# First hand-synchronised version of the whole block: expert-selected gated MLP, head-mixing convolution attention, LoRA projection and top-1 capacity-limited MoE, five engines in one raw block

A Trainium2 kernel in raw Bass, reviewed for correctness before it was run.

## The reference

~~~python
import numpy as np
import jax
import jax.numpy as jnp
def _softmax(x, axis=-1):
    return jax.nn.softmax(x, axis=axis)
def _gelu(x):
    return jax.nn.gelu(x, approximate=True)
def _silu(x):
    return jax.nn.silu(x)
def _sigmoid(x):
    return jax.nn.sigmoid(x)
def _layernorm(x, axis=-1, eps=1e-05):
    m = jnp.mean(x, axis=axis, keepdims=True)
    v = jnp.var(x, axis=axis, keepdims=True)
    return (x - m) / jnp.sqrt(v + eps)
def _scatter_add(tgt, idx, src, axis=0):
    return tgt.at[idx].add(src)
def _segment_sum(src, seg, n):
    return jax.ops.segment_sum(src, seg, n)
kernel_name = 'mk_adaln_attn_ffn_d1_seqx_r8_6bf23b'
def setup_inputs(seed: int=0):
    np.random.seed(seed)
    _w = jnp.asarray
    def _rec_inputs():
        import jax
        import jax.numpy as jnp
        _rk = jax.random.key(seed)
        x = -0.000125 + 0.9999 * jax.random.normal(jax.random.fold_in(_rk, 1), (2, 512, 128), jnp.float32)
        _lenS = 512 - jax.random.randint(jax.random.fold_in(_rk, 7), (2,), 0, max(1, 512 // 4) + 1, jnp.int32)
        _lenS2 = 512 - jax.random.randint(jax.random.fold_in(_rk, 8), (2,), 0, max(1, 512 // 4) + 1, jnp.int32)
        cond_8 = jax.random.uniform(jax.random.fold_in(_rk, 11), (2, 8), jnp.float32, 0.0, 0.983423)
        return (x, cond_8)
    x, cond_8 = _rec_inputs()
    def _L0_cond_setup():
        import jax, jax.numpy as jnp
        import numpy as np
        B, S, D = (16, 256, 128)
        E, H = (8, 256)
        key = jax.random.key(seed)
        ks = jax.random.split(key, 8)
        scale = 0.02
        x = jax.random.normal(ks[0], (B, S, D), dtype=jnp.float32)
        opcode_onehot = jax.random.uniform(ks[1], (B, E), dtype=jnp.float32)
        W_up = jax.random.normal(ks[2], (E, H, D), dtype=jnp.float32) * scale
        b_up = jnp.zeros((E, H), dtype=jnp.float32)
        W_gate = jax.random.normal(ks[3], (E, H, D), dtype=jnp.float32) * scale
        b_gate = jnp.zeros((E, H), dtype=jnp.float32)
        W_down = jax.random.normal(ks[4], (E, D, H), dtype=jnp.float32) * scale
        b_down = jnp.zeros((E, D), dtype=jnp.float32)
        return {'x': x, 'opcode_onehot': opcode_onehot, 'W_up': W_up, 'b_up': b_up, 'W_gate': W_gate, 'b_gate': b_gate, 'W_down': W_down, 'b_down': b_down}
    _L0_cond_all = _L0_cond_setup()
    _L0_cond_in = {k: v for k, v in _L0_cond_all.items() if k in ('W_up', 'b_up', 'W_gate', 'b_gate', 'W_down', 'b_down')}
    del _L0_cond_all
    def _L0_attn_setup():
        import jax, jax.numpy as jnp
        import numpy as np
        from jax import lax
        B, S, E, H, KS = (2, 256, 128, 16, 3)
        DH = E // H
        key = jax.random.key(seed)
        ks = jax.random.split(key, 11)
        s = 1.0 / np.sqrt(E)
        sc = 1.0 / np.sqrt(H * KS)
        return {'query': jax.random.normal(ks[0], (B, S, E), jnp.float32), 'Wq': jax.random.uniform(ks[1], (E, E), jnp.float32, -s, s), 'bq': jax.random.uniform(ks[2], (E,), jnp.float32, -s, s), 'Wk': jax.random.uniform(ks[3], (E, E), jnp.float32, -s, s), 'bk': jax.random.uniform(ks[4], (E,), jnp.float32, -s, s), 'Wv': jax.random.uniform(ks[5], (E, E), jnp.float32, -s, s), 'bv': jax.random.uniform(ks[6], (E,), jnp.float32, -s, s), 'Wo': jax.random.uniform(ks[7], (E, E), jnp.float32, -s, s), 'bo': jax.random.uniform(ks[8], (E,), jnp.float32, -s, s), 'conv_w': jax.random.uniform(ks[9], (H, H, KS), jnp.float32, -sc, sc), 'conv_b': jax.random.uniform(ks[10], (H,), jnp.float32, -sc, sc)}
    _L0_attn_all = _L0_attn_setup()
    _L0_attn_in = {k: v for k, v in _L0_attn_all.items() if k in ('Wq', 'bq', 'Wk', 'bk', 'Wv', 'bv', 'Wo', 'bo', 'conv_w', 'conv_b')}
    del _L0_attn_all
    def _L0_cond2_setup():
        import jax, jax.numpy as jnp
        import numpy as np
        R = 16
        ALPHA = 32.0
        SCALING = ALPHA / R
        key = jax.random.key(seed)
        ks = jax.random.split(key, 6)
        B, T, C, O, E = (16, 1500, 128, 128, 8)
        x = jax.random.normal(ks[0], (B, T, C), dtype=jnp.float32)
        w = jax.random.uniform(ks[1], (B, E), dtype=jnp.float32)
        W_base = jax.random.normal(ks[2], (O, C), dtype=jnp.float32) * 0.02
        b_base = jax.random.normal(ks[3], (O,), dtype=jnp.float32) * 0.02
        As = jax.random.normal(ks[4], (E, R, C), dtype=jnp.float32) * 0.02
        Bs = jax.random.normal(ks[5], (E, O, R), dtype=jnp.float32) * 0.02
        return {'x': x, 'w': w, 'W_base': W_base, 'b_base': b_base, 'As': As, 'Bs': Bs}
    _L0_cond2_all = _L0_cond2_setup()
    _L0_cond2_in = {k: v for k, v in _L0_cond2_all.items() if k in ('W_base', 'b_base', 'As', 'Bs')}
    del _L0_cond2_all
    def _L0_ffn_setup():
        import jax, jax.numpy as jnp
        import numpy as np
        key = jax.random.key(seed)
        ks = jax.random.split(key, 5)
        B, Sq, M, E, H = (4, 256, 128, 8, 512)
        x = jax.random.normal(ks[0], (B, Sq, M), dtype=jnp.float32)
        wg = jax.random.normal(ks[1], (M, E), dtype=jnp.float32) * (1.0 / np.sqrt(M))
        w1 = jax.random.normal(ks[2], (E, M, H), dtype=jnp.float32) * (1.0 / np.sqrt(M))
        b1 = jnp.zeros((E, H), dtype=jnp.float32)
        w2 = jax.random.normal(ks[3], (E, H, M), dtype=jnp.float32) * (1.0 / np.sqrt(H))
        b2 = jnp.zeros((E, M), dtype=jnp.float32)
        return {'x': x, 'wg': wg, 'w1': w1, 'b1': b1, 'w2': w2, 'b2': b2}
    _L0_ffn_all = _L0_ffn_setup()
    _L0_ffn_in = {k: v for k, v in _L0_ffn_all.items() if k in ('wg', 'w1', 'b1', 'w2', 'b2')}
    del _L0_ffn_all
    return {'x': x, 'cond_8': cond_8, 'L0_cond_W_up': _L0_cond_in['W_up'], 'L0_cond_b_up': _L0_cond_in['b_up'], 'L0_cond_W_gate': _L0_cond_in['W_gate'], 'L0_cond_b_gate': _L0_cond_in['b_gate'], 'L0_cond_W_down': _L0_cond_in['W_down'], 'L0_cond_b_down': _L0_cond_in['b_down'], 'L0_attn_Wq': _L0_attn_in['Wq'], 'L0_attn_bq': _L0_attn_in['bq'], 'L0_attn_Wk': _L0_attn_in['Wk'], 'L0_attn_bk': _L0_attn_in['bk'], 'L0_attn_Wv': _L0_attn_in['Wv'], 'L0_attn_bv': _L0_attn_in['bv'], 'L0_attn_Wo': _L0_attn_in['Wo'], 'L0_attn_bo': _L0_attn_in['bo'], 'L0_attn_conv_w': _L0_attn_in['conv_w'], 'L0_attn_conv_b': _L0_attn_in['conv_b'], 'L0_cond2_W_base': _L0_cond2_in['W_base'], 'L0_cond2_b_base': _L0_cond2_in['b_base'], 'L0_cond2_As': _L0_cond2_in['As'], 'L0_cond2_Bs': _L0_cond2_in['Bs'], 'L0_ffn_wg': _L0_ffn_in['wg'], 'L0_ffn_w1': _L0_ffn_in['w1'], 'L0_ffn_b1': _L0_ffn_in['b1'], 'L0_ffn_w2': _L0_ffn_in['w2'], 'L0_ffn_b2': _L0_ffn_in['b2']}
def reference(x, cond_8, L0_cond_W_up, L0_cond_b_up, L0_cond_W_gate, L0_cond_b_gate, L0_cond_W_down, L0_cond_b_down, L0_attn_Wq, L0_attn_bq, L0_attn_Wk, L0_attn_bk, L0_attn_Wv, L0_attn_bv, L0_attn_Wo, L0_attn_bo, L0_attn_conv_w, L0_attn_conv_b, L0_cond2_W_base, L0_cond2_b_base, L0_cond2_As, L0_cond2_Bs, L0_ffn_wg, L0_ffn_w1, L0_ffn_b1, L0_ffn_w2, L0_ffn_b2):
    import jax
    import jax.numpy as jnp
    def _L0_cond_ref(x, opcode_onehot, W_up, b_up, W_gate, b_gate, W_down, b_down):
        import jax, jax.numpy as jnp
        import numpy as np
        B, S, D = (16, 256, 128)
        E, H = (8, 256)
        expert = jnp.argmax(opcode_onehot, axis=-1)
        wu, bu = (W_up[expert], b_up[expert])
        wg, bg = (W_gate[expert], b_gate[expert])
        wd, bd = (W_down[expert], b_down[expert])
        up = jnp.einsum('bsd,bhd->bsh', x, wu) + bu[:, None, :]
        gate = jnp.einsum('bsd,bhd->bsh', x, wg) + bg[:, None, :]
        hidden = jax.nn.silu(up) * gate
        out = jnp.einsum('bsh,bdh->bsd', hidden, wd) + bd[:, None, :]
        return out
    def _L0_attn_ref(query, Wq, bq, Wk, bk, Wv, bv, Wo, bo, conv_w, conv_b):
        import jax, jax.numpy as jnp
        import numpy as np
        from jax import lax
        B, S, E, H, KS = (2, 256, 128, 16, 3)
        DH = E // H
        b, s, e = query.shape
        h, dh = (H, DH)
        Q = (query @ Wq.T + bq).reshape(b, s, h, dh).transpose(0, 2, 1, 3)
        K = (query @ Wk.T + bk).reshape(b, s, h, dh).transpose(0, 2, 1, 3)
        V = (query @ Wv.T + bv).reshape(b, s, h, dh).transpose(0, 2, 1, 3)
        scores = jnp.einsum('bhqd,bhkd->bhqk', Q, K) / np.sqrt(dh).astype(np.float32)
        x = scores.transpose(0, 2, 1, 3).reshape(b * s, h, s)
        x = lax.conv_general_dilated(x, conv_w, window_strides=(1,), padding=[(KS // 2, KS // 2)], dimension_numbers=('NCW', 'OIW', 'NCW'))
        x = x + conv_b[None, :, None]
        scores = x.reshape(b, s, h, s).transpose(0, 2, 1, 3)
        weights = jax.nn.softmax(scores, axis=-1)
        out = jnp.einsum('bhqk,bhkd->bqhd', weights, V).reshape(b, s, e)
        return out @ Wo.T + bo
    def _L0_cond2_ref(x, w, W_base, b_base, As, Bs):
        import jax, jax.numpy as jnp
        import numpy as np
        R = 16
        ALPHA = 32.0
        SCALING = ALPHA / R
        out = jnp.einsum('btc,oc->bto', x, W_base) + b_base
        h = jnp.einsum('btc,erc->bter', x, As)
        lora = jnp.einsum('bter,eor,be->bto', h, Bs, w)
        return out + lora * SCALING
    def _L0_ffn_ref(x, wg, w1, b1, w2, b2):
        import jax, jax.numpy as jnp
        import numpy as np
        B, Sq, M = x.shape
        E = wg.shape[1]
        S = B * Sq
        C = S // E
        xt = x.reshape(S, M)
        gates = jax.nn.softmax(xt @ wg, axis=-1)
        expert_idx = jnp.argmax(gates, axis=-1)
        mask1 = jax.nn.one_hot(expert_idx, E, dtype=xt.dtype)
        locations = jnp.cumsum(mask1, axis=0) - 1.0
        pos = jnp.sum(locations * mask1, axis=1).astype(jnp.int32)
        keep = (pos < C).astype(xt.dtype)
        gate_val = jnp.sum(gates * mask1, axis=1) * keep
        slot = expert_idx.astype(jnp.int32) * C + jnp.clip(pos, 0, C - 1)
        disp = jnp.zeros((E * C, M), dtype=xt.dtype).at[slot].add(xt * keep[:, None])
        disp = disp.reshape(E, C, M)
        h = jax.nn.relu(jnp.einsum('ecm,emh->ech', disp, w1) + b1[:, None, :])
        eo = jnp.einsum('ech,ehm->ecm', h, w2) + b2[:, None, :]
        out = eo.reshape(E * C, M)[slot] * gate_val[:, None]
        return out.reshape(B, Sq, M)
    x = x + _L0_attn_ref(_L0_cond_ref(x, cond_8, L0_cond_W_up, L0_cond_b_up, L0_cond_W_gate, L0_cond_b_gate, L0_cond_W_down, L0_cond_b_down), L0_attn_Wq, L0_attn_bq, L0_attn_Wk, L0_attn_bk, L0_attn_Wv, L0_attn_bv, L0_attn_Wo, L0_attn_bo, L0_attn_conv_w, L0_attn_conv_b)
    x = x + _L0_ffn_ref(_L0_cond2_ref(x, cond_8, L0_cond2_W_base, L0_cond2_b_base, L0_cond2_As, L0_cond2_Bs), L0_ffn_wg, L0_ffn_w1, L0_ffn_b1, L0_ffn_w2, L0_ffn_b2)
    return x
_drawn_inputs = setup_inputs
def setup_inputs(seed=0):
    import zlib
    import numpy as np
    out = dict(_drawn_inputs(seed))
    spreads = {'L0_cond_b_up': (0.0, 0.8),
     'L0_cond_b_gate': (0.0, 0.8),
     'L0_cond_b_down': (0.0, 0.1),
     'L0_ffn_b1': (0.0, 0.701),
     'L0_ffn_b2': (0.0, 0.481)}
    factors = {'L0_cond_W_up': 8.0,
     'L0_cond_W_gate': 8.0,
     'L0_cond_W_down': 8.0,
     'L0_attn_Wq': 8.0,
     'L0_attn_bq': 8.0,
     'L0_attn_Wk': 8.0,
     'L0_attn_bk': 200.0,
     'L0_attn_conv_w': 8.0,
     'L0_attn_conv_b': 64.0,
     'L0_cond2_b_base': 4.177,
     'L0_cond2_As': 2.959,
     'L0_cond2_Bs': 2.883,
     'L0_attn_bv': 2.744}
    for name, (base, spread) in spreads.items():
        noise = np.random.default_rng([zlib.crc32(name.encode()), seed]).standard_normal(out[name].shape)
        drawn = base * np.exp(spread * noise) if base else spread * noise
        out[name] = jnp.asarray(drawn.astype(out[name].dtype))
    for name, factor in factors.items():
        out[name] = (out[name] * factor).astype(out[name].dtype)
    return out
~~~

## The kernel

A first version; none has passed the check yet.

The kernel computes the whole layer in one launch on hand-placed SBUF and eight PSUM banks. The convolution over heads is folded into the keys, so each output head becomes one 128-deep product of Q with a tap-weighted K. That product is split into high and low f32r halves and taken in three matmuls.
A four-bank score ring running three tiles ahead keeps PE, ACT, DVE and Pool busy inside per-engine `Fori` loops. The MoE dispatches and combines with one-hot matmuls built from slot numbers, and the f32r high/low split keeps those nearly exact.

~~~python
import numpy as np
import concourse.bass as bass
from concourse import mybir
from contextlib import ExitStack
B, S, C = 2, 512, 128
H, DH, TAPS = 16, 8, 3
E, HE, HID = 8, 256, 512
T = B * S
NT = T // 128
QT = S // 128
G = 4
NG = H // G
U = G * QT
AHEAD = 3
CAP = T // E
VW = 32
NJ = HID // 128
BQ, BK, BO, BB, CW = 0, 1, 2, 3, 4
CB = CW + H * TAPS
B1 = CB + H
WG = B1 + E * NJ
LW = WG + E
BV = LW + B
NCOLS = BV + C
WU, WGT, WD, EB = 0, HE, 2 * HE, 2 * HE + 2 * C
EW = EB + 5
ID, TRI, IO8, IP, IOTA = 0, 128, 256, 264, 272
NCONST = IOTA + E * CAP
def build(nc, cond, wexp, xT, wqkvo, lora, cols, b2row, w1, w2, consts, out):
    f32, f32r = mybir.dt.float32, mybir.dt.float32r
    u32 = mybir.dt.uint32
    ALU, ACT, AX = mybir.AluOpType, mybir.ActivationFunctionType, mybir.AxisListType
    with ExitStack() as ctx:
        def sb(name, shape, dt=f32):
            return ctx.enter_context(nc.sbuf_tensor(name, shape, dt))
        def sem(name):
            return ctx.enter_context(nc.semaphore(name))
        banks = [ctx.enter_context(nc.psum_tensor(n, [128, 512], f32))
                 for n in ("sc0", "sc1", "sc2", "sc3", "tp0", "tp1", "pvbank", "misc")]
        SC, TP, PV, MISC = banks[0:4], banks[4:6], banks[6], banks[7]
        condS = sb("condS", [1, B * E])
        cmax = sb("cmax", [1, B * 8])
        cidx = sb("cidx", [1, B * 8], u32)
        we = sb("we", [128, B, EW])
        hb = sb("hb", [128, B, 2])
        xTs = sb("xTs", [128, T])
        wq = sb("wq", [128, 4, 128])
        lo_w = sb("lo_w", [128, 3, 128])
        bs = sb("bs", [128, B, 128])
        weff = sb("weff", [128, B, 128])
        col = sb("col", [128, NCOLS])
        b2s = sb("b2s", [1, E * C])
        w1s = sb("w1s", [128, E, HID])
        w2s = sb("w2s", [128, E, NJ, C])
        cst = sb("cst", [128, NCONST])
        ones = sb("ones", [128, 128])
        ident, tri = cst[:, ID:ID + 128], cst[:, TRI:TRI + 128]
        yT = sb("yT", [128, B, S])
        q32 = sb("q32", [128, S])
        Qh = sb("Qh", [128, B, S], f32r)
        Ql = sb("Ql", [128, B, S], f32r)
        Kp = sb("Kp", [128, B, S + 2])
        V = sb("V", [128, B, QT, H, DH])
        Vst = sb("Vst", [128, QT, G, VW])
        cwS = sb("cwS", [128, 2, TAPS])
        ta = sb("ta", [128, S])
        tc_ = sb("tc_", [128, S])
        td = sb("td", [128, S])
        kc = sb("kc", [128, S])
        Kh = sb("Kh", [128, 2, S], f32r)
        Kl = sb("Kl", [128, 2, S], f32r)
        nmax = sb("nmax", [128, 4])
        nbias = sb("nbias", [128, 4])
        Pb = sb("Pb", [128, 4, S])
        PT = sb("PT", [128, G, QT, S])
        RAW = sb("RAW", [128, NG, S])
        rec = sb("rec", [128, QT, H])
        O = sb("O", [128, QT, C])
        OT = sb("OT", [128, S])
        x1T = sb("x1T", [128, S])
        X1 = sb("X1", [128, NT, C])
        zT = sb("zT", [128, S])
        Zh = sb("Zh", [128, NT, C], f32r)
        Zl = sb("Zl", [128, NT, C], f32r)
        lg = sb("lg", [128, QT, E])
        es = sb("es", [128, QT, E])
        eq = sb("eq", [128, QT, E])
        mask = sb("mask", [128, NT, E])
        r1 = sb("r1", [128, 8, QT])
        slot = sb("slot", [128, NT])
        gval = sb("gval", [128, NT])
        diag = sb("diag", [128, QT, 128])
        SR = sb("SR", [128, T])
        D = sb("D", [128, NT, T], f32r)
        EOh, EOl = Zh, Zl
        flat = PT[:, :, :, :].rearrange("p g k s -> p (g k s)")
        Ub = [[flat[:, (4 * b + i) * 512:(4 * b + i + 1) * 512] for i in range(2)] for b in range(B)]
        Tb = [[flat[:, (4 * b + 2 + i) * 512:(4 * b + 3 + i) * 512] for i in range(2)] for b in range(B)]
        Sb_ = [[flat[:, 4096 + (4 * b + i) * 512:4096 + (4 * b + i + 1) * 512] for i in range(2)] for b in range(B)]
        Hb = [[flat[:, 4096 + (4 * b + 2 + i) * 512:4096 + (4 * b + 3 + i) * 512] for i in range(2)] for b in range(B)]
        DT = flat[:, 0:1024]
        HT = [flat[:, 1024 + 512 * i:1536 + 512 * i].rearrange("p (j s) -> p j s", j=NJ) for i in range(2)]
        CT = flat[:, 2048:3072]
        OUT = flat[:, 3072:4096].rearrange("p (t m) -> p t m", t=NT)
        names = """cond cmax cidx we0 we1 xt wq lora cols b2 w1 w2 cst outd
            hb bsc ones kpad vpad wefmm wefe
            mlp ut sm hm ymm yev qmm kmm vmm qev qhi qlo kev vev
            cw ac d kc hi lo sc nm nb ex tp evd eva vst pv raw
            otr rcp on o2t ote wo x1 xtr xte zmm zte ztr zhi zlo lgm nl nla esr nr msk cum rt
            slt dg srm sre disp0 dsp dtea dted hmm heva hevd eom eoh eol dt2 cmb ctea cted ftr fo""".split()
        s = {n: sem("s_" + n) for n in names}
        block = ctx.enter_context(nc.Block())
        @block.sync
        def _(sp):
            sp.dma_start(condS[:, :], cond).then_inc(s["cond"], 16)
            sp.dma_start(xTs[:, :], xT).then_inc(s["xt"], 16)
            sp.wait_ge(s["cidx"], B)
            for b in range(B):
                e = sp.value_load(cidx[0:1, 8 * b:8 * b + 1], min_val=0, max_val=E - 1)
                sp.dma_start(we[:, b:b + 1, :], wexp[bass.ds(e, 1), :, :].rearrange("e p n -> p e n"))\
                    .then_inc(s[f"we{b}"], 16)
            sp.dma_start(w1s[:, :, :], w1).then_inc(s["w1"], 16)
            sp.dma_start(w2s[:, :, :, :], w2).then_inc(s["w2"], 16)
            sp.dma_start(b2s[:, :], b2row).then_inc(s["b2"], 16)
            for t in range(NT):
                sp.wait_ge(s["fo"], t + 1)
                sp.dma_start(out[t * 128:(t + 1) * 128, :], OUT[:, t, :]).then_inc(s["outd"], 16)
            sp.wait_ge(s["outd"], 16 * NT)
        @block.gpsimd
        def _(pool):
            pool.memset(ones[:, :], 1.0).then_inc(s["ones"], 1)
            for b in range(B):
                pool.memset(Kp[:, b, 0:1], 0.0).then_inc(s["kpad"], 1)
                pool.memset(Kp[:, b, S + 1:S + 2], 0.0).then_inc(s["kpad"], 1)
            pool.memset(Vst[:, :, :, DH:DH + 1], 1.0).then_inc(s["vpad"], 1)
            pool.memset(Vst[:, :, :, DH + 1:VW], 0.0).then_inc(s["vpad"], 1)
            pool.wait_ge(s["cols"], 16)
            def fetch_taps(hd, o, n):
                src = col[:, CW + TAPS * o:CW + TAPS * (o + 1)] if isinstance(o, int) else \
                    col[:, bass.ds(CW + TAPS * o, TAPS)]
                pool.wait_ge(s["d"], hd)
                pool.tensor_copy(cwS[:, n, :], src).then_inc(s["cw"], 1)
            def low_half(hd, n):
                pool.wait_ge(s["cw"], hd + 2)
                pool.wait_ge(s["hi"], hd + 1)
                pool.tensor_tensor(Kl[:, n, :], kc[:, :], Kh[:, n, :].bitcast(f32), ALU.subtract)\
                    .then_inc(s["lo"], 1)
            def outer_taps(hd, b, n):
                pool.tensor_scalar(ta[:, :], Kp[:, b, 0:S], cwS[:, n, 0:1], 1.0, ALU.mult, ALU.mult)\
                    .then_inc(s["ac"], 1)
                pool.tensor_scalar(tc_[:, :], Kp[:, b, 2:S + 2], cwS[:, n, 2:3], 1.0, ALU.mult, ALU.mult)\
                    .then_inc(s["ac"], 1)
                pool.wait_ge(s["ac"], 2 * hd + 2)
                pool.wait_ge(s["kc"], hd)
                pool.tensor_tensor(td[:, :], ta[:, :], tc_[:, :], ALU.add).then_inc(s["d"], 1)
            pool.wait_ge(s["kpad"], 2 * B)
            pool.wait_ge(s["kev"], 1)
            fetch_taps(0, 0, 0)
            pool.wait_ge(s["cw"], 1)
            outer_taps(0, 0, 0)
            for hd in range(2):
                fetch_taps(hd + 1, hd + 1, (hd + 1) % 2)
                low_half(hd, hd)
                outer_taps(hd + 1, 0, (hd + 1) % 2)
            pool.wait_ge(s["kev"], 2)
            def group(b, g):
                for j in range(G):
                    hd = H * b + G * g + j
                    o = G * g + j + 3
                    over = isinstance(g, int) and o >= H
                    if isinstance(g, int) and hd + 3 >= B * H:
                        if hd + 2 < B * H:
                            pool.wait_ge(s["hi"], hd + 3)
                            pool.tensor_tensor(Kl[:, j % 2, :], kc[:, :], Kh[:, j % 2, :].bitcast(f32),
                                               ALU.subtract).then_inc(s["lo"], 1)
                        continue
                    fetch_taps(hd + 3, o - H if over else o, (j + 1) % 2)
                    low_half(hd + 2, j % 2)
                    outer_taps(hd + 3, b + 1 if over else b, (j + 1) % 2)
            for b in range(B):
                with pool.Fori(0, NG - 1) as g:
                    group(b, g)
                group(b, NG - 1)
        @block.scalar
        def _(act):
            act.dma_start(col[:, :], cols).then_inc(s["cols"], 16)
            act.dma_start(wq[:, :, :], wqkvo).then_inc(s["wq"], 16)
            act.dma_start(lo_w[:, :, :], lora).then_inc(s["lora"], 16)
            act.dma_start(cst[:, :], consts).then_inc(s["cst"], 16)
            def high_first(hd):
                act.wait_ge(s["kc"], hd + 1)
                act.activation(Kh[:, hd, :], kc[:, :], ACT.Copy).then_inc(s["hi"], 1)
            for b in range(B):
                act.wait_ge(s["hb"], b + 1)
                for i in range(2):
                    act.wait_ge(s["mlp"], 4 * b + i + 1)
                    act.activation(Ub[b][i], SC[i][:, :], ACT.Identity, bias=hb[:, b, i:i + 1], scale=0.5)\
                        .then_inc(s["ut"], 1)
                    act.activation(Tb[b][i], SC[i][:, :], ACT.Tanh, bias=hb[:, b, i:i + 1], scale=0.5)\
                        .then_inc(s["ut"], 1)
                if b == 1:
                    high_first(0)
                act.wait_ge(s["kmm"], b + 1)
                act.activation(Kp[:, b, 1:S + 1], PV[:, :], ACT.Identity, bias=col[:, BK:BK + 1])\
                    .then_inc(s["kev"], 1)
                act.wait_ge(s["qev"], b + 1)
                act.activation(Qh[:, b, :], q32[:, :], ACT.Copy).then_inc(s["qhi"], 1)
            high_first(1)
            def high_half(hd, n):
                act.wait_ge(s["kc"], hd + 1)
                act.wait_ge(s["sc"], QT * (hd - 1))
                act.activation(Kh[:, n, :], kc[:, :], ACT.Copy).then_inc(s["hi"], 1)
            def exp(n, k):
                act.wait_ge(s["nb"], n + 1)
                act.wait_ge(s["tp"], n - 3)
                act.activation(Pb[:, k, :], SC[k][:, :], ACT.Exp, bias=nbias[:, k:k + 1])\
                    .then_inc(s["ex"], 1)
            def stage_values(b, g):
                gi = NG * b + g
                act.wait_ge(s["pv"], gi)
                src = V[:, b, :, bass.ds(G * g, G), :] if not isinstance(g, int) else \
                    V[:, b, :, G * g:G * g + G, :]
                act.activation(Vst[:, :, :, 0:DH], src, ACT.Copy).then_inc(s["vst"], 1)
            def group(b, g):
                n0 = U * (NG * b + g)
                for u in range(U):
                    if not isinstance(g, int) or n0 + u + AHEAD < U * NG * B:
                        exp(n0 + u + AHEAD, (u + AHEAD) % 4)
                    if u % 2 == 1:
                        act.wait_ge(s["tp"], n0 + u + 1)
                        act.wait_ge(s["pv"], NG * b + g)
                        act.activation(PT[:, u // QT, :, (u % QT) * 128:(u % QT + 1) * 128],
                                       TP[1][:, :].rearrange("p (k q) -> p k q", k=QT), ACT.Copy)\
                            .then_inc(s["eva"], 1)
                    hd = H * b + G * g + u // QT
                    if u % QT == 1 and (not isinstance(g, int) or hd + 2 < B * H):
                        high_half(hd + 2, (u // QT) % 2)
                    if u == 2:
                        stage_values(b, g)
            act.wait_ge(s["vev"], B)
            act.wait_ge(s["vpad"], 2)
            for k in range(AHEAD):
                act.wait_ge(s["nb"], k + 1)
                act.activation(Pb[:, k, :], SC[k][:, :], ACT.Exp, bias=nbias[:, k:k + 1])\
                    .then_inc(s["ex"], 1)
            def after(b):
                act.wait_ge(s["o2t"], b + 1)
                act.activation(OT[:, :], MISC[:, :], ACT.Copy).then_inc(s["ote"], 1)
                act.wait_ge(s["xtr"], b + 1)
                act.activation(X1[:, QT * b:QT * (b + 1), :], MISC[:, :].rearrange("p (t m) -> p t m", t=QT),
                               ACT.Copy).then_inc(s["xte"], 1)
                act.wait_ge(s["ztr"], b + 1)
                act.activation(Zh[:, QT * b:QT * (b + 1), :], MISC[:, :].rearrange("p (t m) -> p t m", t=QT),
                               ACT.Copy).then_inc(s["zhi"], 1)
                act.wait_ge(s["nl"], b + 1)
                act.activation(es[:, :, :], lg[:, :, :], ACT.Exp).then_inc(s["nla"], 1)
                act.wait_ge(s["srm"], b + 1)
                act.activation(SR[:, S * b:S * (b + 1)], MISC[:, :], ACT.Copy).then_inc(s["sre"], 1)
            for b in range(B):
                with act.Fori(0, NG - 1) as g:
                    group(b, g)
                group(b, NG - 1)
                after(b)
            act.wait_ge(s["dsp"], 1)
            act.activation(DT[:, 0:512], SC[0][:, :], ACT.Copy).then_inc(s["dtea"], 1)
            for e in range(E):
                if e % 2 == 0:
                    act.wait_ge(s["hmm"], e + 1)
                    if e >= 2:
                        act.wait_ge(s["eom"], e - 1)
                    for j in range(NJ):
                        act.activation(HT[0][:, j, :], SC[2][:, j * 128:(j + 1) * 128], ACT.Relu,
                                       bias=col[:, B1 + NJ * e + j:B1 + NJ * e + j + 1]).then_inc(s["heva"], 1)
                act.wait_ge(s["eom"], e + 1)
                act.activation(EOh[:, e, :], TP[e % 2][:, 0:C], ACT.Copy).then_inc(s["eoh"], 1)
            act.wait_ge(s["cmb"], 1)
            act.activation(CT[:, 0:512], PV[:, :], ACT.Copy).then_inc(s["ctea"], 1)
        @block.vector
        def _(dve):
            dve.wait_ge(s["cond"], 16)
            for b in range(B):
                dve.max(cmax[:, 8 * b:8 * b + 8], condS[:, E * b:E * b + E]).then_inc(s["cmax"], 1)
            for b in range(B):
                dve.wait_ge(s["cmax"], b + 1)
                dve.max_index(cidx[:, 8 * b:8 * b + 8], cmax[:, 8 * b:8 * b + 8],
                              condS[:, E * b:E * b + E]).then_inc(s["cidx"], 1)
            dve.wait_ge(s["lora"], 16)
            dve.wait_ge(s["cols"], 16)
            for b in range(B):
                dve.tensor_scalar(bs[:, b, :], lo_w[:, 1, :], col[:, LW + b:LW + b + 1], 2.0,
                                  ALU.mult, ALU.mult).then_inc(s["bsc"], 1)
            for b in range(B):
                dve.wait_ge(s[f"we{b}"], 16)
                dve.tensor_scalar(hb[:, b, :], we[:, b, EB:EB + 2], 0.5, None, ALU.mult).then_inc(s["hb"], 1)
            for b in range(B):
                dve.wait_ge(s["wefmm"], b + 1)
                dve.tensor_tensor(weff[:, b, :], MISC[:, 0:C], lo_w[:, 2, :], ALU.add).then_inc(s["wefe"], 1)
            def middle_tap(hd, b, o):
                at = CW + TAPS * o + 1
                w = col[:, at:at + 1] if isinstance(o, int) else col[:, bass.ds(at, 1)]
                dve.wait_ge(s["d"], hd + 1)
                dve.wait_ge(s["lo"], hd)
                dve.scalar_tensor_tensor(kc[:, :], Kp[:, b, 1:S + 1], w, td[:, :], ALU.mult, ALU.add)\
                    .then_inc(s["kc"], 1)
            for b in range(B):
                for i in range(2):
                    dve.wait_ge(s["ut"], 4 * b + 2 * i + 2)
                    dve.scalar_tensor_tensor(Sb_[b][i], Tb[b][i], 1.0, Ub[b][i], ALU.add, ALU.mult)\
                        .then_inc(s["sm"], 1)
                if b == 1:
                    middle_tap(0, 0, 0)
                for i in range(2):
                    dve.wait_ge(s["sm"], 2 * b + i + 1)
                    dve.wait_ge(s["mlp"], 4 * b + 3 + i)
                    dve.scalar_tensor_tensor(Hb[b][i], SC[2 + i][:, :], we[:, b, EB + 2 + i:EB + 3 + i],
                                             Sb_[b][i], ALU.add, ALU.mult).then_inc(s["hm"], 1)
                dve.wait_ge(s["ymm"], b + 1)
                dve.tensor_scalar(yT[:, b, :], TP[0][:, :], we[:, b, EB + 4:EB + 5], None, ALU.add)\
                    .then_inc(s["yev"], 1)
                dve.wait_ge(s["qmm"], b + 1)
                if b:
                    dve.wait_ge(s["qhi"], b)
                    dve.wait_ge(s["qlo"], b)
                dve.tensor_scalar(q32[:, :], TP[1][:, :], col[:, BQ:BQ + 1], float(DH) ** -0.5,
                                  ALU.add, ALU.mult).then_inc(s["qev"], 1)
                dve.wait_ge(s["vmm"], b + 1)
                bv = col[:, BV:BV + C].rearrange("p (h d) -> p h d", d=DH)
                for k in range(QT):
                    v = dve.tensor_tensor(V[:, b, k, :, :], MISC[:, k * 128:(k + 1) * 128]
                                          .rearrange("p (h d) -> p h d", d=DH), bv, ALU.add)
                v.then_inc(s["vev"], 1)
                dve.wait_ge(s["qhi"], b + 1)
                dve.tensor_tensor(Ql[:, b, :], q32[:, :], Qh[:, b, :].bitcast(f32), ALU.subtract)\
                    .then_inc(s["qlo"], 1)
            def maximum(n, k):
                dve.wait_ge(s["sc"], n + 1)
                dve.tensor_reduce(nmax[:, k:k + 1], SC[k][:, :], AX.X, ALU.max, negate=True)\
                    .then_inc(s["nm"], 1)
            def shift(n, k, o):
                cb = col[:, CB + o:CB + o + 1] if isinstance(o, int) else col[:, bass.ds(CB + o, 1)]
                dve.wait_ge(s["nm"], n + 1)
                dve.tensor_scalar(nbias[:, k:k + 1], nmax[:, k:k + 1], cb, cb, ALU.subtract, ALU.add)\
                    .then_inc(s["nb"], 1)
            def group(b, g):
                n0 = U * (NG * b + g)
                for u in range(U):
                    m = u + AHEAD
                    go = not isinstance(g, int) or n0 + m < U * NG * B
                    over = isinstance(g, int) and G * g + m // QT >= H
                    if go:
                        maximum(n0 + m, m % 4)
                    if u % 2 == 0:
                        dve.wait_ge(s["tp"], n0 + u + 1)
                        dve.wait_ge(s["pv"], NG * b + g)
                        dve.tensor_copy(PT[:, u // QT, :, (u % QT) * 128:(u % QT + 1) * 128],
                                        TP[0][:, :].rearrange("p (k q) -> p k q", k=QT))\
                            .then_inc(s["evd"], 1)
                    if go:
                        shift(n0 + m, m % 4, G * g + m // QT - (H if over else 0))
                    hd = H * b + G * g + u // QT
                    if u % QT == 0 and (not isinstance(g, int) or hd + 2 < B * H):
                        nxt = isinstance(g, int) and G * g + u // QT + 2 >= H
                        middle_tap(hd + 2, b + 1 if nxt else b, G * g + u // QT + 2 - (H if nxt else 0))
                dve.wait_ge(s["pv"], NG * b + g + 1)
                dst = RAW[:, bass.ds(g, 1), :] if not isinstance(g, int) else RAW[:, g:g + 1, :]
                dve.tensor_copy(dst, PV[:, :].rearrange("p (a q) -> p a q", a=1)).then_inc(s["raw"], 1)
            middle_tap(1, 0, 1)
            for k in range(AHEAD):
                maximum(k, k)
                shift(k, k, 0)
            def after(b):
                tiles = slice(QT * b, QT * (b + 1))
                for q in range(QT):
                    dve.wait_ge(s["otr"], QT * b + q + 1)
                    t = MISC[:, :].rearrange("p (h w) -> p h w", w=VW)
                    if b:
                        dve.wait_ge(s["o2t"], b)
                    dve.reciprocal(rec[:, q, :], t[:, :, DH]).then_inc(s["rcp"], 1)
                    dve.wait_ge(s["rcp"], QT * b + q + 1)
                    r = rec[:, q, :].rearrange("p (h a) -> p h a", a=1)
                    dve.tensor_tensor(O[:, q, :].rearrange("p (h d) -> p h d", d=DH), t[:, :, 0:DH],
                                      r.broadcast_to([128, H, DH]), ALU.mult).then_inc(s["on"], 1)
                dve.wait_ge(s["wo"], b + 1)
                dve.scalar_tensor_tensor(x1T[:, :], MISC[:, :], col[:, BO:BO + 1], xTs[:, S * b:S * (b + 1)],
                                         ALU.add, ALU.add).then_inc(s["x1"], 1)
                dve.wait_ge(s["zmm"], b + 1)
                dve.tensor_scalar(zT[:, :], MISC[:, :], col[:, BB:BB + 1], None, ALU.add).then_inc(s["zte"], 1)
                dve.wait_ge(s["zhi"], b + 1)
                dve.tensor_tensor(Zl[:, tiles, :], MISC[:, :].rearrange("p (t m) -> p t m", t=QT),
                                  Zh[:, tiles, :].bitcast(f32), ALU.subtract).then_inc(s["zlo"], 1)
                n = [0]
                def step(ins):
                    n[0] += 1
                    ins.then_inc(s["nr"], 1)
                    dve.wait_ge(s["nr"], 14 * b + n[0])
                def over_experts(a):
                    return a.rearrange("p (t a) -> p t a", a=1).broadcast_to([128, QT, E])
                io8 = cst[:, IO8:IO8 + E].rearrange("p (a e) -> p a e", a=1).broadcast_to([128, QT, E])
                lmax, ssum, rs, gmax, idx, pos, keep, s1 = (r1[:, i, :] for i in range(8))
                L = MISC[:, 0:QT * E].rearrange("p (t e) -> p t e", e=E)
                dve.wait_ge(s["lgm"], b + 1)
                step(dve.tensor_reduce(lmax, L, AX.X, ALU.max))
                dve.tensor_tensor(lg[:, :, :], L, over_experts(lmax), ALU.subtract).then_inc(s["nl"], 1)
                dve.wait_ge(s["nla"], b + 1)
                step(dve.tensor_reduce(ssum, es[:, :, :], AX.X, ALU.add))
                step(dve.reciprocal(rs, ssum))
                step(dve.tensor_tensor(es[:, :, :], es[:, :, :], over_experts(rs), ALU.mult))
                step(dve.tensor_reduce(gmax, es[:, :, :], AX.X, ALU.max))
                step(dve.tensor_tensor(eq[:, :, :], es[:, :, :], over_experts(gmax), ALU.is_equal))
                step(dve.scalar_tensor_tensor(eq[:, :, :], eq[:, :, :], -float(E), io8, ALU.mult, ALU.add))
                step(dve.tensor_reduce(idx, eq[:, :, :], AX.X, ALU.min))
                step(dve.tensor_scalar(s1, idx, float(E), None, ALU.add))
                dve.tensor_tensor(mask[:, tiles, :], io8, over_experts(s1), ALU.is_equal).then_inc(s["msk"], 1)
                dve.wait_ge(s["cum"], b + 1)
                cum = MISC[:, 64:64 + QT * E].rearrange("p (t e) -> p t e", e=E)
                step(dve.tensor_tensor(eq[:, :, :], cum, mask[:, tiles, :], ALU.mult))
                step(dve.tensor_reduce(pos, eq[:, :, :], AX.X, ALU.add))
                step(dve.tensor_scalar(keep, pos, float(CAP), None, ALU.is_le))
                dve.tensor_tensor(gval[:, tiles], gmax, keep, ALU.mult).then_inc(s["rt"], 1)
                step(dve.scalar_tensor_tensor(s1, idx, float(CAP), pos, ALU.mult, ALU.add))
                step(dve.tensor_tensor(s1, s1, keep, ALU.mult))
                dve.tensor_scalar(slot[:, tiles], s1, -1.0, None, ALU.add).then_inc(s["slt"], 1)
                dve.wait_ge(s["slt"], b + 1)
                if b:
                    dve.wait_ge(s["srm"], b)
                for q in range(QT):
                    dve.tensor_scalar(diag[:, q, :], ident, slot[:, QT * b + q:QT * b + q + 1], None, ALU.mult)\
                        .then_inc(s["dg"], 1)
                for q in range(QT):
                    t = QT * b + q
                    dve.tensor_scalar(D[:, t, :], cst[:, IOTA:IOTA + T], slot[:, t:t + 1], None, ALU.is_equal)\
                        .then_inc(s["disp0"], 1)
            for b in range(B):
                with dve.Fori(0, NG - 1) as g:
                    group(b, g)
                group(b, NG - 1)
                if b == 0:
                    dve.wait_ge(s["cst"], 16)
                after(b)
            dve.wait_ge(s["dsp"], 2)
            dve.tensor_copy(DT[:, 512:1024], SC[1][:, :]).then_inc(s["dted"], 1)
            dve.wait_ge(s["sre"], B)
            def spread(e):
                dve.tensor_scalar(D[:, e, :], SR[:, :], cst[:, IP + e:IP + e + 1], None, ALU.is_equal)\
                    .then_inc(s["dt2"], 1)
            for e in range(E):
                if e % 2 == 1:
                    dve.wait_ge(s["hmm"], e + 1)
                    if e >= 3:
                        dve.wait_ge(s["eom"], e - 1)
                    for j in range(NJ):
                        dve.tensor_scalar(HT[1][:, j, :], SC[3][:, j * 128:(j + 1) * 128],
                                          col[:, B1 + NJ * e + j:B1 + NJ * e + j + 1], 0.0, ALU.add, ALU.max)\
                            .then_inc(s["hevd"], 1)
                spread(e)
                dve.wait_ge(s["eoh"], e + 1)
                dve.tensor_tensor(EOl[:, e, :], TP[e % 2][:, 0:C], EOh[:, e, :].bitcast(f32), ALU.subtract)\
                    .then_inc(s["eol"], 1)
            dve.wait_ge(s["cmb"], 2)
            dve.tensor_copy(CT[:, 512:1024], MISC[:, :]).then_inc(s["cted"], 1)
            for t in range(NT):
                dve.wait_ge(s["ftr"], t // QT + 1)
                bank = SC[t // QT]
                dve.scalar_tensor_tensor(OUT[:, t, :], bank[:, (t % QT) * 128:(t % QT + 1) * 128],
                                         gval[:, t:t + 1], X1[:, t, :], ALU.mult, ALU.add).then_inc(s["fo"], 1)
        @block.tensor
        def _(pe):
            pe.wait_ge(s["lora"], 16)
            for b in range(B):
                pe.wait_ge(s["bsc"], b + 1)
                if b:
                    pe.wait_ge(s["wefe"], b)
                pe.matmul(MISC[:, 0:C], lo_w[:, 0, :], bs[:, b, :], start=True, stop=True).then_inc(s["wefmm"], 1)
            pe.wait_ge(s["xt"], 16)
            pe.wait_ge(s["wq"], 16)
            for b in range(B):
                x = xTs[:, S * b:S * (b + 1)]
                pe.wait_ge(s[f"we{b}"], 16)
                for i in range(4):
                    if b:
                        if i < 2:
                            pe.wait_ge(s["ut"], 4 * (b - 1) + 2 * i + 2)
                        else:
                            pe.wait_ge(s["hm"], 2 * (b - 1) + i - 1)
                    pe.matmul(SC[i][:, :], we[:, b, i * 128:(i + 1) * 128], x, start=True, stop=True)\
                        .then_inc(s["mlp"], 1)
                if b:
                    pe.wait_ge(s["yev"], b)
                for i in range(2):
                    pe.wait_ge(s["hm"], 2 * b + i + 1)
                    mm = pe.matmul(TP[0][:, :], we[:, b, WD + i * C:WD + (i + 1) * C], Hb[b][i],
                                   start=(i == 0), stop=(i == 1))
                mm.then_inc(s["ymm"], 1)
                pe.wait_ge(s["yev"], b + 1)
                if b:
                    pe.wait_ge(s["kev"], b)
                pe.matmul(PV[:, :], wq[:, 1, :], yT[:, b, :], start=True, stop=True).then_inc(s["kmm"], 1)
                if b:
                    pe.wait_ge(s["qev"], b)
                pe.matmul(TP[1][:, :], wq[:, 0, :], yT[:, b, :], start=True, stop=True).then_inc(s["qmm"], 1)
                if b == 0:
                    pe.wait_ge(s["wefe"], B)
                else:
                    pe.wait_ge(s["vev"], b)
                for k in range(QT):
                    mm = pe.matmul(MISC[:, k * 128:(k + 1) * 128], yT[:, b, k * 128:(k + 1) * 128], wq[:, 2, :],
                                   start=True, stop=True)
                mm.then_inc(s["vmm"], 1)
            def scores(n, hd, b, u):
                k, q = u % 4, u % QT
                qh, ql = Qh[:, b, q * 128:(q + 1) * 128], Ql[:, b, q * 128:(q + 1) * 128]
                h2 = (u // QT) % 2
                if q == 0:
                    pe.wait_ge(s["hi"], hd + 1)
                    pe.wait_ge(s["lo"], hd + 1)
                pe.wait_ge(s["ex"], n - 3)
                pe.matmul(SC[k][:, :], ql, Kh[:, h2, :], start=True, stop=False)
                pe.matmul(SC[k][:, :], qh, Kl[:, h2, :], start=False, stop=False)
                pe.matmul(SC[k][:, :], qh, Kh[:, h2, :], start=False, stop=True).then_inc(s["sc"], 1)
            def group(b, g):
                gi = NG * b + g
                n0 = U * gi
                for u in range(U):
                    m = u + AHEAD
                    if not isinstance(g, int) or n0 + m < U * NG * B:
                        over = isinstance(g, int) and g == NG - 1 and m >= U
                        scores(n0 + m, H * b + G * g + m // QT, b + 1 if over else b, m)
                    pe.wait_ge(s["ex"], n0 + u + 1)
                    if u % 2 == 0:
                        pe.wait_ge(s["evd"], (U // 2) * gi + u // 2)
                    else:
                        pe.wait_ge(s["eva"], (U // 2) * gi + u // 2)
                    for k in range(QT):
                        mm = pe.transpose(TP[u % 2][:, k * 128:(k + 1) * 128],
                                          Pb[:, u % 4, k * 128:(k + 1) * 128], ident)
                    mm.then_inc(s["tp"], 1)
                pe.wait_ge(s["evd"], (U // 2) * gi + U // 2)
                pe.wait_ge(s["eva"], (U // 2) * gi + U // 2)
                pe.wait_ge(s["vst"], gi + 1)
                pe.wait_ge(s["raw"], gi)
                for k in range(QT):
                    for j in range(G):
                        mm = pe.matmul(PV[32 * j:32 * j + VW, :], Vst[:, k, j, :], PT[:, j, k, :],
                                       start=(k == 0), stop=(k == QT - 1))
                mm.then_inc(s["pv"], 1)
            def after(b):
                pe.wait_ge(s["raw"], NG * (b + 1))
                for q in range(QT):
                    if q or b:
                        pe.wait_ge(s["on"] if q else s["sre"], QT * b + q if q else b)
                    for g in range(NG):
                        mm = pe.transpose(MISC[:, g * 128:(g + 1) * 128], RAW[:, g, q * 128:(q + 1) * 128], ident)
                    mm.then_inc(s["otr"], 1)
                pe.wait_ge(s["on"], QT * (b + 1))
                for q in range(QT):
                    mm = pe.transpose(MISC[:, q * 128:(q + 1) * 128], O[:, q, :], ident)
                mm.then_inc(s["o2t"], 1)
                pe.wait_ge(s["ote"], b + 1)
                pe.matmul(MISC[:, :], wq[:, 3, :], OT[:, :], start=True, stop=True).then_inc(s["wo"], 1)
                pe.wait_ge(s["x1"], b + 1)
                for q in range(QT):
                    mm = pe.transpose(MISC[:, q * 128:(q + 1) * 128], x1T[:, q * 128:(q + 1) * 128], ident)
                mm.then_inc(s["xtr"], 1)
                pe.wait_ge(s["xte"], b + 1)
                pe.matmul(MISC[:, :], weff[:, b, :], x1T[:, :], start=True, stop=True).then_inc(s["zmm"], 1)
                pe.wait_ge(s["zte"], b + 1)
                for q in range(QT):
                    mm = pe.transpose(MISC[:, q * 128:(q + 1) * 128], zT[:, q * 128:(q + 1) * 128], ident)
                mm.then_inc(s["ztr"], 1)
                pe.wait_ge(s["zlo"], b + 1)
                for q in range(QT):
                    mm = pe.matmul(MISC[:, q * E:(q + 1) * E], zT[:, q * 128:(q + 1) * 128], col[:, WG:WG + E],
                                   start=True, stop=True)
                mm.then_inc(s["lgm"], 1)
                pe.wait_ge(s["msk"], b + 1)
                for q in range(QT):
                    t = QT * b + q
                    for p in range(t + 1):
                        mm = pe.matmul(MISC[:, 64 + q * E:64 + (q + 1) * E], ones[:, :] if p < t else tri,
                                       mask[:, p, :], start=(p == 0), stop=(p == t))
                mm.then_inc(s["cum"], 1)
                pe.wait_ge(s["dg"], QT * (b + 1))
                pe.matmul(MISC[:, :], ones[:, :], diag[:, :, :], start=True, stop=True).then_inc(s["srm"], 1)
            pe.wait_ge(s["cst"], 16)
            pe.wait_ge(s["ones"], 1)
            pe.wait_ge(s["hm"], 2 * B)
            for k in range(AHEAD):
                if k == 0:
                    pe.wait_ge(s["qhi"], B)
                    pe.wait_ge(s["qlo"], B)
                qh, ql = Qh[:, 0, k * 128:(k + 1) * 128], Ql[:, 0, k * 128:(k + 1) * 128]
                if k == 0:
                    pe.wait_ge(s["hi"], 1)
                    pe.wait_ge(s["lo"], 1)
                pe.matmul(SC[k][:, :], ql, Kh[:, 0, :], start=True, stop=False)
                pe.matmul(SC[k][:, :], qh, Kl[:, 0, :], start=False, stop=False)
                pe.matmul(SC[k][:, :], qh, Kh[:, 0, :], start=False, stop=True).then_inc(s["sc"], 1)
            for b in range(B):
                with pe.Fori(0, NG - 1) as g:
                    group(b, g)
                group(b, NG - 1)
                after(b)
            for h in range(2):
                for t in range(NT):
                    if h == 0:
                        pe.wait_ge(s["disp0"], t + 1)
                    pe.matmul(SC[h][:, :], Zl[:, t, :], D[:, t, 512 * h:512 * (h + 1)],
                              start=(t == 0), stop=False)
                    mm = pe.matmul(SC[h][:, :], Zh[:, t, :], D[:, t, 512 * h:512 * (h + 1)],
                                   start=False, stop=(t == NT - 1))
                mm.then_inc(s["dsp"], 1)
            def up(e):
                pe.wait_ge(s["dtea"], 1)
                pe.wait_ge(s["dted"], 1)
                if e >= 2:
                    pe.wait_ge(s[("heva", "hevd")[e % 2]], NJ * (e // 2))
                for j in range(NJ):
                    mm = pe.matmul(SC[2 + e % 2][:, j * 128:(j + 1) * 128], w1s[:, e, j * 128:(j + 1) * 128],
                                   DT[:, e * CAP:(e + 1) * CAP], start=True, stop=True)
                mm.then_inc(s["hmm"], 1)
            def down(e):
                pe.wait_ge(s[("heva", "hevd")[e % 2]], NJ * (e // 2 + 1))
                if e >= 2:
                    pe.wait_ge(s["eol"], e - 1)
                bank = TP[e % 2][:, 0:C]
                pe.matmul(bank, ones[0:1, :], b2s[0:1, e * C:(e + 1) * C], start=True, stop=False)
                for j in range(NJ):
                    mm = pe.matmul(bank, HT[e % 2][:, j, :], w2s[:, e, j, :], start=False, stop=(j == NJ - 1))
                mm.then_inc(s["eom"], 1)
            def combine(e):
                pe.wait_ge(s["eol"], e + 1)
                pe.wait_ge(s["dt2"], e + 1)
                for h, bank in enumerate((PV, MISC)):
                    pe.matmul(bank[:, :], EOl[:, e, :], D[:, e, 512 * h:512 * (h + 1)], start=(e == 0), stop=False)
                    mm = pe.matmul(bank[:, :], EOh[:, e, :], D[:, e, 512 * h:512 * (h + 1)],
                                   start=False, stop=(e == E - 1))
                    if e == E - 1:
                        mm.then_inc(s["cmb"], 1)
            pe.wait_ge(s["w1"], 16)
            pe.wait_ge(s["w2"], 16)
            pe.wait_ge(s["b2"], 16)
            pe.wait_ge(s["sre"], B)
            up(0)
            for e in range(E):
                if e + 1 < E:
                    up(e + 1)
                down(e)
                if e:
                    combine(e - 1)
            combine(E - 1)
            for h in range(2):
                pe.wait_ge(s[("ctea", "cted")[h]], 1)
                for q in range(QT):
                    t = QT * h + q
                    mm = pe.transpose(SC[h][:, q * 128:(q + 1) * 128], CT[:, t * 128:(t + 1) * 128], ident)
                mm.then_inc(s["ftr"], 1)
def kernel(**a):
    import concourse.bacc as bacc
    from concourse.bass_utils import run_bass_kernel_spmd
    a = {k: np.asarray(v) for k, v in a.items()}
    f = np.float32
    p = "L0_cond_"
    parts = [a[p + "W_up"].transpose(0, 2, 1), a[p + "W_gate"].transpose(0, 2, 1),
             a[p + "W_down"].transpose(0, 2, 1).reshape(E, 2, 128, C).transpose(0, 2, 1, 3).reshape(E, 128, 2 * C),
             a[p + "b_up"].reshape(E, 2, 128).transpose(0, 2, 1),
             a[p + "b_gate"].reshape(E, 2, 128).transpose(0, 2, 1),
             a[p + "b_down"].reshape(E, C, 1)]
    q = "L0_attn_"
    cols = [a[q + "bq"].reshape(C, 1), a[q + "bk"].reshape(C, 1), a[q + "bo"].reshape(C, 1),
            a["L0_cond2_b_base"].reshape(C, 1),
            np.repeat(a[q + "conv_w"].transpose(1, 0, 2), DH, axis=0).reshape(C, H * TAPS),
            np.repeat(a[q + "conv_b"].reshape(1, H), 128, axis=0),
            a["L0_ffn_b1"].reshape(E * NJ, 128).T, a["L0_ffn_wg"],
            np.repeat(a["cond_8"], 16, axis=1).T, np.repeat(a[q + "bv"].reshape(1, C), 128, axis=0)]
    lane = np.arange(128)
    consts = np.concatenate([
        np.eye(128), lane[:, None] <= lane[None, :],
        np.repeat((np.arange(E) + E)[None], 128, axis=0),
        lane[:, None] + CAP * np.arange(E)[None],
        np.repeat(np.arange(E * CAP)[None], 128, axis=0)], axis=1).astype(f)
    arrays = {
        "cond": a["cond_8"].reshape(1, B * E),
        "wexp": np.concatenate(parts, axis=2),
        "xT": a["x"].reshape(T, C).T,
        "wqkvo": np.stack([a[q + n].T for n in ("Wq", "Wk", "Wv", "Wo")], axis=1),
        "lora": np.stack([a["L0_cond2_As"].reshape(128, C),
                          a["L0_cond2_Bs"].transpose(0, 2, 1).reshape(128, C), a["L0_cond2_W_base"].T], axis=1),
        "cols": np.concatenate(cols, axis=1),
        "b2row": a["L0_ffn_b2"].reshape(1, E * C),
        "w1": a["L0_ffn_w1"].transpose(1, 0, 2),
        "w2": a["L0_ffn_w2"].reshape(E, NJ, 128, C).transpose(2, 0, 1, 3),
        "consts": consts,
    }
    arrays = {"in_" + k: np.ascontiguousarray(v) for k, v in arrays.items()}
    nc = bacc.Bacc("TRN2", target_bir_lowering=False, num_devices=1)
    args = [nc.dram_tensor(k, v.shape, mybir.dt.from_np(v.dtype), kind="ExternalInput").ap()
            for k, v in arrays.items()]
    out = nc.dram_tensor("out", (T, C), mybir.dt.float32, kind="ExternalOutput").ap()
    build(nc, *args, out)
    r = run_bass_kernel_spmd(nc, [arrays], core_ids=[0])
    return r.results[0]["out"].reshape(B, S, C)
~~~

## The check

The check is the build for the chip, then a run in the instruction-level simulator with its race detector on. The run must end, and the outputs must be finite and agree with the reference within bounds. The ways it can end:

A. it passes
B. a data race: two accesses to the same memory (SBUF, PSUM or DRAM) that nothing orders, a PSUM bank conflict among them
C. a semaphore race: a wait that different increments can meet, or an increment or clear that is not ordered with a wait and can change what the wait sees
D. deadlock or hang: instructions wait on each other for ever, whether the build finds the cycle, the simulator stops, or the run times out
E. NaN or inf turns up in an output or on the way
F. wrong values: finite, but they differ from the reference by more than the check allows
G. a read of memory that was never written or still holds another tile's data, or an access out of bounds
H. the build refuses the kernel: no space, an operand or instruction that the hardware rules do not allow, or a check of the builder such as low-precision accumulation
I. the chip stops the program with an error

## The review, before the run

**Space.** The SBUF tensors sum to about 210,300 bytes per partition, the largest being `PT` and `D` at 32 KiB each and `w1s` and `w2s` at 16 KiB each. The Trainium skill's SBUF page gives about 208 KiB (212,992 bytes) usable, so it fits with under 3 KiB spare. PSUM is exactly eight 2 KiB banks. There are 93 named semaphores.

**Score ring.** `scores(n)` waits `ex >= n-3`, so bank `n%4` has been read by `exp(n-4)`. The max read of that tile is covered because exp waits on `nb`. `exp(n)` waits `tp >= n-3`, which frees `Pb[n%4]`. `nmax` and `nbias` reuse follows through `sc`.

**Transposes and PV.** Even tiles use `TP[0]` and DVE, odd tiles `TP[1]` and ACT. PE waits `(U//2)*gi + u//2`, exactly the earlier evictions of that parity. `PT` is rewritten only after `pv >= gi`, `Vst` likewise, and `PV` after `raw >= gi`. The four PV groups open together sit in different 32-partition quadrants, and the skill's PSUM page states that these are independent.

**Key pipeline.**
- `td` is rewritten after `kc >= hd`, and `ta`/`tc_` after `d >= hd`.
- `kc` is rewritten after `lo >= hd`, which implies `hi`.
- `Kh[n]` is rewritten after `sc >= QT*(hd-1)`, so the head two back is finished.
- `cwS` is read after `cw >= hd+2`.
- At the tail, head 31 gets its low half in the `hd+2 < B*H` branch. At the batch crossing, `o - H` and `b + 1` agree on Pool and DVE.

**Deadlock walk.** The scores of relative head 2 at PE u=5 need the DVE tap at u=0 and the ACT high half at u=1. Head 4 at u=13 needs u=8 and u=9. At a group end, DVE waits for `pv` only after issuing the shifts that ACT needs to reach u=15. In the prologue, `middle_tap(0,0,0)` needs only the first `kev`. No cycle was found.

**MISC in `after(b)`.** Every PE overwrite waits for the last reader: `on`, `ote`, `x1`, `xte`, `zte`, `zlo`, `msk`, `dg`, then `sre` for the next batch. `step` is called 14 times, matching `14 * b + n[0]`. DVE read-after-write pairs pass through `cmax`, `nr`, `rcp`, `nm`, `sm`, `slt` or a round trip through another engine.

**MoE phase.** `D` is overwritten by `spread` after `dsp >= 2`. `EOh`/`EOl` replace `Zh`/`Zl` after PE has finished dispatch. `HT`, `SC[2+e%2]` and `TP[e%2]` are guarded by `eom >= e-1`, `heva`/`hevd` and `eol >= e-1`. `DT`, `HT`, `CT` and `OUT` are disjoint ranges of `flat`.

**Bank conflicts and semaphores.** ACT and DVE share a bank only in sequence. Each semaphore has one incrementing engine or DMA stream. `outd` is waited for only at its total of 128.

**Layouts and values.** Weight packing, `CW` tap order, zero-padded keys, the inclusive cumsum with `is_le CAP`, and slot −1 for dropped tokens match the reference. Padding columns of `Vst` and `Kp` are written. `(nmax - cb) + cb` is −max up to a rounding common to the row, and the denominator removes it.

**Numerics.** The scaled inputs give scores with a spread in the low thousands, so softmax is close to a hard choice. Dropping `ql*Kl` costs roughly 1e-4 in a score if f32r keeps about 12 bits. A top-1 routing flip would damage whole tokens, but over 1024 tokens it is a chance of a few percent.

**Least trust.** Builder acceptance is the weak spot:
- the M=32 fp32 matmul into `PV[96:128]`;
- DVE pointer scalars at register offsets, `col[:, bass.ds(...)]`;
- many register-valued waits in an unrolled `Fori` body;
- the 3-D moving operand `diag[:, :, :]` against a 2-D output.

The skill's TensorE page allows a start partition of 96, and nothing read here contradicts the other three.

A 60%, B 7%, C 2%, D 5%, E 2%, F 8%, G 2%, H 13%, I 1%

Forecast: A

## The result

The version passed the check.

## Why

No earlier attempt and no run with a part left out is shown. The pass decides the outcome; the reasons below are read from the code. Each slip named here was not run.

**Score banks and `Pb`.** `scores` waits `pe.wait_ge(s["ex"], n - 3)`. When it passes, `exp(n-4)`, the last reader of bank `n % 4`, is done. That exp waited on `nb`, so the DVE maximum of the same bank is done too. `exp` waits `act.wait_ge(s["tp"], n - 3)`, which frees the `Pb` slot of tile `n-4`. Inside `group` this PE wait repeats a count already met: before the previous step's transposes PE waited `pe.wait_ge(s["ex"], n0 + u + 1)`, which for that step is the same number.

**The single `kc` and the two `Kh`/`Kl` buffers.** `middle_tap` waits `dve.wait_ge(s["lo"], hd)`. The low half of head `hd-1` waited for its high half, so both readers of `kc` are done. `high_half(hd)` waits `act.wait_ge(s["sc"], QT * (hd - 1))`, which is `4*(hd-2) + 4`: all four score tiles of head `hd-2`, the previous owner of the buffer. `Kl` has no `sc` wait of its own. It is covered because `low_half` waits `hi >= hd + 1`.

**The end of the key pipeline.** In the last group the base head is 28.
- At `j = 0`, Pool makes the taps of head 31 and the low half of head 30.
- At `j = 1`, `hd + 3` is 32, and the inner branch makes the low half of head 31 in buffer `j % 2 = 1`, its parity.
- At `j = 2` and `j = 3` nothing is left.

Without that inner branch PE would wait for `lo >= 32` for ever.

**Four open groups in `PV`.** The loop runs `k` outside and `j` inside, so four accumulations are open in one bank. `PV[32 * j:32 * j + VW, :]` with `VW = 32` gives each a whole quadrant, and a start clears written bits per bank and quadrant. Groups that share a quadrant of one bank are not independent, because a start by one clears the written bits of both.

**Padding.** `Vst` columns `DH + 1` to `VW` are set to zero and column `DH` to one. Every row of `PV` is therefore defined before `RAW` is transposed, and the ones column yields the softmax denominator.

**`MISC` in `after(b)`.** Each PE overwrite waits for the last reader: `on`, `ote`, `x1`, `xte`, `zte`, `zlo`, `msk`, `dg`, and `sre` for the next batch. `zlo` also covers ACT's read, since DVE waited `zhi`. There are nine `step` calls before the mask and five after it, which fits `14 * b + n[0]`. A fifteenth call without a new base would weaken every wait of batch 1 by one.

**Expert phase.** `up(e)` waits `NJ * (e // 2)`, so the hidden bank has been read; `down(e)` waits `eol >= e - 1`, so `TP[e % 2]` has been read by DVE and, through `eoh`, by ACT. `D` is rewritten only after `dsp >= 2`. The last use of `cmb` depends on order: PE increments after `PV`, then after `MISC`; ACT takes 1 and DVE takes 2. With the tuple reversed, ACT could read `PV` while its last matmuls were still due.

**Routing.** Multiplying the tie mask by `-E`, adding `io8` and taking the minimum picks the first maximum, as `argmax` does. A dropped token gets slot −1, matches no iota value, and has `gval` zero.

**Not settled.** The pass does not say how far the outputs were from the bounds, nor how closely the simulator rounds f32r. The omitted `ql`·`Kl` product and the chance of a routing flip are shown only to be harmless for these inputs.

## On a chip

Left open are the real rounding of the f32r products, the real error of `Exp` and `Tanh`, and whether a top-1 choice near a tie then flips a whole token. Engine timing may also differ there, though every shared bank found in the reading has a semaphore between its users. This rests on the code; nothing shown ran on a chip.

## The review in hindsight

The forecast was right. The step that decided it was taking each reused buffer back to its last reader with numbers: `sc >= QT*(hd-1)` for the key buffers, the tail branch for head 31, the fourteen `step` calls, and the walk of u=0, 1, 5, 8, 9 and 13 that found no cycle. The space sum also holds: the listed tensors add to 210,296 bytes.

Its distrust of the builder proved empty. All four items, the M=32 matmul at partition 96, the register-offset scalars, the register-valued waits and the 3-D moving operand, were accepted.

Three places were thinner than the rest. "ACT and DVE share a bank only in sequence" is stated without a line; part of the support is the `TP[0]`/`TP[1]` split, `nb` before `exp`, `zhi` before `zlo` and `eoh` before `eol`. The two-step `cmb` count, where one semaphore releases two banks and the order of the increments matters, was not worked out. The numeric estimates, such as 1e-4 in a score, were not derived from the inputs, and about them the pass shows only that the result stayed within bounds.

## What to carry to other kernels

In a hand-synchronised pipeline, write for each reused buffer which earlier tile or head last read it, turn that into a semaphore count, and compare it with the wait; follow chains where one wait covers a second reader. Work the last trips separately, because work done ahead is cut off there and may need a special branch to finish. When several accumulation groups, each with its own start, are open in one PSUM bank, check that each owns whole 32-partition quadrants.
